# A change to a kernel

A Trainium2 kernel in raw Bass. Each change is traced through the code before it is run; then its result is given, and at the end why.

## The inputs

From the reference program:

~~~python
kernel_name = 'mk_xattn_seq_d1_seqx_r4_2f63df'
_drawn_inputs = setup_inputs
def setup_inputs(seed: int=0):
    np.random.seed(seed)
    _w = jnp.asarray
    def _rec_inputs():
        import jax
        import jax.numpy as jnp
        _rk = jax.random.key(seed)
        x = -0.0003929 + 0.9999 * jax.random.normal(jax.random.fold_in(_rk, 1), (8, 512, 256), jnp.float32)
        _lenS = 512 - jax.random.randint(jax.random.fold_in(_rk, 7), (8,), 0, max(1, 512 // 4) + 1, jnp.int32)
        _lenS2 = 512 - jax.random.randint(jax.random.fold_in(_rk, 8), (8,), 0, max(1, 512 // 4) + 1, jnp.int32)
        _ctx_1024P = jax.random.normal(jax.random.fold_in(_rk, 11), (8, 16, 256), jnp.float32)
        _ctx_1024c = jax.random.dirichlet(jax.random.fold_in(_rk, 511), 0.3 * jnp.ones((16,), jnp.float32), (8, 512))
        _ctx_1024t = jnp.einsum('bsk,bkd->bsd', _ctx_1024c, _ctx_1024P)
        _ctx_1024t = _ctx_1024t * jax.lax.rsqrt(jnp.mean(jnp.square(_ctx_1024t)) + 1e-12) * 0.953939
        ctx_1024 = 0.000227908 + 0.99994 * (_ctx_1024t + 0.3 * jax.random.normal(jax.random.fold_in(_rk, 611), (8, 512, 256), jnp.float32))
        itok_BxS_0_255 = jax.random.randint(jax.random.fold_in(_rk, 12), (8, 512), 0, 64, jnp.int32)
        return (x, ctx_1024, itok_BxS_0_255)
    x, ctx_1024, itok_BxS_0_255 = _rec_inputs()
    def _L0_xattn_setup():
        import jax, jax.numpy as jnp
        import numpy as np
        import math
        EPS_RMS = 1.1920929e-07
        EPS_DEN = 1e-06
        def rmsnorm(x, gamma):
            ms = jnp.mean(x * x, axis=-1, keepdims=True)
            return x * jax.lax.rsqrt(ms + EPS_RMS) * gamma
        key = jax.random.key(seed)
        ks = jax.random.split(key, 8)
        B, T, K, D = (4, 1024, 64, 256)
        x_tokens = jax.random.normal(ks[0], (B, T, D), dtype=jnp.float32)
        ctx = jax.random.normal(ks[1], (B, K, D), dtype=jnp.float32)
        idx = jnp.sort(jax.random.randint(ks[2], (B, T), 0, K), axis=-1)
        s = 1.0 / math.sqrt(D)
        Wq = jax.random.normal(ks[3], (D, D), dtype=jnp.float32) * s
        Wk = jax.random.normal(ks[4], (D, D), dtype=jnp.float32) * s
        Wv = jax.random.normal(ks[5], (D, D), dtype=jnp.float32) * s
        Wo = jax.random.normal(ks[6], (D, D), dtype=jnp.float32) * s
        return {'x_tokens': x_tokens, 'ctx': ctx, 'ctx_index_per_token': idx, 'gamma_q': jnp.ones((D,), jnp.float32), 'gamma_kv': jnp.ones((D,), jnp.float32), 'Wq': Wq, 'Wk': Wk, 'Wv': Wv, 'Wo': Wo}
    _L0_xattn_all = _L0_xattn_setup()
    _L0_xattn_in = {k: v for k, v in _L0_xattn_all.items() if k in ('gamma_q', 'gamma_kv', 'Wq', 'Wk', 'Wv', 'Wo')}
    del _L0_xattn_all
    return {'x': x, 'ctx_1024': ctx_1024, 'itok_BxS_0_255': itok_BxS_0_255, 'L0_xattn_gamma_q': _L0_xattn_in['gamma_q'], 'L0_xattn_gamma_kv': _L0_xattn_in['gamma_kv'], 'L0_xattn_Wq': _L0_xattn_in['Wq'], 'L0_xattn_Wk': _L0_xattn_in['Wk'], 'L0_xattn_Wv': _L0_xattn_in['Wv'], 'L0_xattn_Wo': _L0_xattn_in['Wo']}
def setup_inputs(seed=0):
    import zlib
    import numpy as np
    out = dict(_drawn_inputs(seed))
    spreads = {'L0_xattn_gamma_q': (1.0, 0.2), 'L0_xattn_gamma_kv': (1.0, 0.2)}
    factors = {}
    for name, (base, spread) in spreads.items():
        noise = np.random.default_rng([zlib.crc32(name.encode()), seed]).standard_normal(out[name].shape)
        drawn = base * np.exp(spread * noise) if base else spread * noise
        out[name] = jnp.asarray(drawn.astype(out[name].dtype))
    for name, factor in factors.items():
        out[name] = (out[name] * factor).astype(out[name].dtype)
    return out
~~~

## The kernel

This version passes the check below. Parts that the changes do not touch are left out, as marked.

~~~python
from contextlib import ExitStack
import concourse.bass as bass
from concourse import mybir
F32 = mybir.dt.float32
F32R = mybir.dt.float32r
I32 = mybir.dt.int32
ALU = mybir.AluOpType
ACT = mybir.ActivationFunctionType
AX = mybir.AxisListType
B, S, D, H = 8, 512, 256, 16
HD = D // H
P = 128
KC = D // P
TPB = S // P
NT = B * TPB
NP = NT // 2
WIN = 3
BLK = 64
ROWS = BLK + WIN - 1
# ... lines 20 to 22 left out
SQ_SCALE = (HD * EPS_DEN / D) ** 0.5
DEN_LEAST = HD * EPS_DEN * EPS_RMS
AHEAD = 2
# ... lines 26 to 39 left out
    for sem, n in waits:
        eng.wait_ge(sem, n)
def over_batches(eng, body, alone=1):
    for b in range(alone):
        body(b)
    with eng.Fori(alone, B - AHEAD) as b:
        body(b)
    for b in range(B - AHEAD, B):
        body(b)
GROUPS = ((0,), (1,), (2, 3), (4, 5), (6, 7))
# ... lines 50 to 55 stand in the diff
            return stack.enter_context(nc.sbuf_tensor(name, shape, dt))
        def pb(name, shape):
            return stack.enter_context(nc.psum_tensor(name, shape, F32))
        def sem(name):
            return stack.enter_context(nc.semaphore(name))
        wq_hl = sb("wq_hl", [P, 2, KC, D], F32R)
        wkv_hl = sb("wkv_hl", [P, 2, KC, 2 * D], F32R)
        wo_hl = sb("wo_hl", [P, 2, KC, D], F32R)
        gamma_sb = sb("gamma_sb", [P, 2, KC])
        gq_sb = gamma_sb[:, 0, :]
# ... lines 66 to 89 left out
        x_sb = sb("x_sb", [P, NT, D])
# ... lines 91 to 124 left out
        score = sb("score", [P, 2, 2 * WIN * H])
        w_raw = sb("w_raw", [P, 2 * WIN * H])
        den = sb("den", [P, 2, H])
        den_max = sb("den_max", [P, 2, H])
        den_inv = sb("den_inv", [P, 2, H])
        w_sb = sb("w_sb", [P, 2, 2 * WIN * H])
        v_sb = sb("v_sb", [P, 2, 2 * WIN * D])
        wv = sb("wv", [P, 2, 2 * WIN * D])
        aT_hl = sb("aT_hl", [P, 2, 2, 2, KC, P], F32R)
        o_sb = sb("o_sb", [P, 2, 2 * D])
# ... lines 135 to 138 left out
        w_tile = by_tile(w_sb)
        v_tile = by_tile(v_sb)
        wv_tile = by_tile(wv)
        o_tile = by_tile(o_sb)
        spread_i32 = wv[:, 0, 0:S].bitcast(I32)
        wo_raw = wv[:, 1, 0:KC * D].rearrange("p (k n) -> p k n", k=KC)
        wq_raw = v_tile[:, TPB - 1, 0:KC * D].rearrange("p (k n) -> p k n", k=KC)
        wkv_raw = o_sb[:, :, :].rearrange("p t d -> p (t d)").rearrange("p (k n) -> p k n", k=KC)
# ... lines 147 to 156 left out
        a_ps = pb("a_ps", [P, 512])
        o_ps = pb("o_ps", [P, 512])
# ... lines 159 to 161 left out
        first_keys = (a_ps[:, 0:D], o_ps[:, 0:D], kv_ps[:, 0:D])
        first_values = (v_ps[:, 0, 0:D], v_ps[:, 1, 0:D], a_ps[:, D:2 * D])
        shifted_ps = q_ps[:, 384:384 + WIN]
        last_banks = (a_ps, v_ps[:, 0, :])
        rect_ps = q_ps[:, 0:2 * WIN * H]
        den_ps = q_ps[:, 128:128 + 2 * H].rearrange("p (t h) -> p t h", t=2)
        inv_ps = q_ps[:, 192:192 + 2 * H].rearrange("p (t h) -> p t h", t=2)
# ... lines 169 to 178 left out
        norm_ps = [bank[0:rows, at:at + 2 * B].rearrange("r (n u) -> r n u", n=2)
                   for bank, rows, at in ((q_ps, ROWS, 256), (o_ps, P, 256))]
# ... lines 181 to 251 left out
        rectified = sem("rectified")
        squared = sem("squared")
        summed = sem("summed")
        bounded = sem("bounded")
        inverted = sem("inverted")
        pair_w = sem("pair_w")
        pair_wv = sem("pair_wv")
        pair_aT = sem("pair_aT")
        pair_ahigh = sem("pair_ahigh")
        pair_asplit = sem("pair_asplit")
# ... lines 262 to 267 stand in the diff
        last_ahigh = [sem(f"last_ahigh{s}") for s in range(2)]
        last_asplit = [sem(f"last_asplit{s}") for s in range(2)]
        last_o = [sem(f"last_o{s}") for s in range(2)]
        prior_res = sem("prior_res")
        last_res = [sem(f"last_res{s}") for s in range(2)]
        xT_high = sem("xT_high")
        xT_split = sem("xT_split")
        idx_loaded = sem("idx_loaded")
        ctx_squared = sem("ctx_squared")
        onehot_ready = sem("onehot_ready")
# ... lines 278 to 297 left out
        x_batch = x_sb[:, :, :].rearrange("p (b i) d -> p b i d", i=TPB)
        def weigh_tile(engine, i):
            return engine.tensor_tensor(
                wv_tile[:, i % 2, :].rearrange("p (a d) -> p a d", d=HD), v_tile[:, i, :].rearrange("p (a d) -> p a d", d=HD),
                w_tile[:, i, :].unsqueeze(2).to_broadcast([P, WIN * H, HD]), ALU.mult)
        def a_bank(t):
            return (a_ps, q_ps)[t % 2]
        def o_bank(t):
            return (o_ps, kv_ps)[t % 2]
# ... lines 307 to 322 left out
        def _(sp):
# ... lines 324 to 338 left out
            sp.dma_start(cT[:, AHEAD:B, :],
                         ctx_cols[AHEAD:B, 1].rearrange("b p k r -> p b (k r)")).then_inc(ctx_loaded, 16)
            sp.dma_start(wo_raw[:, :, :], wo).then_inc(wo_here, 16)
            def place_table(u, slot):
                dst = table[:, slot, :, :]
                for j in range(WIN):
                    sp.dma_start(dst[0:BLK, j, :].bitcast(F32), kv_hi[j:j + BLK, :].bitcast(F32)).then_inc(table_loaded, 16)
                sp.wait_ge(lo_ready, u + 1)
                for j in range(WIN):
                    sp.dma_start(dst[BLK:P, j, :].bitcast(F32), kv_lo[j:j + BLK, :].bitcast(F32)).then_inc(table_loaded, 16)
# ... lines 349 to 354 stand in the diff
                    sp.wait_ge(cols_split, g + 1)
                    load_columns(g + 2)
                def place_rows(b, n, src, half, here):
                    at = BLK * (b % 2) if n > 1 else 0
                    for j in range(WIN):
                        if n == 1:
                            to, frm = slice(half, half + BLK), slice(j, j + BLK)
                        else:
                            first, end = (1, BLK) if j == 0 else (0, BLK) if j == 1 else (0, BLK - 1)
                            to, frm = slice(half + first, half + end), slice(at + first + j - 1, at + end + j - 1)
                        sp.dma_start(table[to, b, j, :].bitcast(F32), src[frm, :].bitcast(F32)).then_inc(here, 16)
# ... lines 366 to 399 left out
                sp.dma_start(out[B - 1][:, 0:2, :], x_sb[:, NT - 4:NT - 2, :]).then_inc(stored, 16)
                sp.wait_ge(last_res[1], 1)
                sp.dma_start(out[B - 1][:, 3:4, :], x_sb[:, NT - 1:NT, :]).then_inc(stored, 16)
# ... lines 403 to 450 left out
        def _(pool):
# ... lines 452 to 458 left out
            for j in range(WIN):
                last = nc.gpsimd.affine_select(out=shift[:, j, :].rearrange("p (h r) -> p h r", h=2),
# ... lines 461 to 463 left out
            last.then_inc(shift_ready, 1)
# ... lines 465 to 470 left out
            def near():
                def square_contexts():
                    pool.wait_ge(ctx_first, 16)
                    pool.wait_ge(ctx_loaded, 16)
                    for n in range(AHEAD, EDGE):
                        last = nc.gpsimd.tensor_tensor(two_columns(two_sq[:, n - AHEAD]), two_contexts(n), two_contexts(n),
                                                       ALU.mult)
                    last.then_inc(cT_squared, 1)
                    edges = edge_columns.unsqueeze(2).to_broadcast([P, KC, P // B, B])
                    nc.gpsimd.tensor_tensor(edge_sq[:, :, :].rearrange("p k (n u) -> p k n u", u=B), edges, edges,
                                            ALU.mult).then_inc(cT_squared, 1)
                def columns_low(g):
                    pool.wait_ge(cols_high, g + 1)
                    nc.gpsimd.tensor_tensor(xT_hl[:, g % 2, 1].rearrange("p s k t -> p (s k t)"),
                                            xT[:, g % 2].rearrange("p s k t -> p (s k t)"),
                                            xT_hl[:, g % 2, 0].rearrange("p s k t -> p (s k t)").bitcast(F32),
                                            ALU.subtract).then_inc(cols_split, 1)
                def weigh(g):
                    pool.wait_ge(tile_v_copied, 2 * g + 2)
                    if g >= 2:
                        pool.wait_ge(pair_aT, g - 1)
                    pool.wait_ge(pair_w, g + 1)
# ... lines 493 to 499 stand in the diff
                        pool.wait_ge(tile_v_copied, NT - 2)
                        pool.wait_ge(pair_aT, NP - 3)
                        pool.wait_ge(pair_w, NP - 1)
                    return nc.gpsimd.tensor_tensor(
                        wv[:, 0, s * n:(s + 1) * n].rearrange("p (a d) -> p a d", d=HD),
                        v_sb[:, 0, s * n:(s + 1) * n].rearrange("p (a d) -> p a d", d=HD),
                        w_sb[:, 0, s * WIN * H:(s + 1) * WIN * H].unsqueeze(2).to_broadcast([P, WIN * H, HD]), ALU.mult)
                def weigh_last():
                    n = WIN * D
                    pool.wait_ge(tile_v_copied, NT - 1)
                    pool.wait_ge(pair_aT, NP - 2)
                    pool.wait_ge(pair_w, NP)
                    nc.gpsimd.tensor_tensor(
                        wv[:, 1, 0:n].rearrange("p (a d) -> p a d", d=HD),
                        v_sb[:, 1, 0:n].rearrange("p (a d) -> p a d", d=HD),
                        w_sb[:, 1, 0:WIN * H].unsqueeze(2).to_broadcast([P, WIN * H, HD]),
# ... lines 516 to 523 stand in the diff
                split_wo()
                for g in range(NP):
                    if g + 2 < NP:
                        columns_low(g + 2)
                    if g == NP - 1:
                        weigh_prior(0).then_inc(prior_wv, 1)
# ... lines 530 to 535 stand in the diff
                residual(NP - 3)
            def other():
                def split_columns(t, i):
                    pool.wait_ge(xT_high, t + 1)
                    nc.gpsimd.tensor_tensor(xT_hl[:, i // 2, 1, i % 2], xT[:, i // 2, i % 2],
                                            xT_hl[:, i // 2, 0, i % 2].bitcast(F32), ALU.subtract).then_inc(xT_split, 1)
                def residual(t, i):
                    pool.wait_ge(o_copied, t + 1)
                    nc.gpsimd.tensor_tensor(x_sb[:, t, :], o_tile[:, i % TPB, :], x_sb[:, t, :], ALU.add).then_inc(res_ready, 1)
                split_columns(0, 0)
# ... lines 546 to 568 left out
        def _(act):
# ... lines 570 to 574 left out
            def ctx_sqrt(g, slots, rows=ROWS):
                act.wait_ge(ctx_var, g + 1)
                nc.scalar.activation(c_root_all[0:rows, slots], c_var_all[0:rows, slots], ACT.Sqrt).then_inc(ctx_root, 1)
            def wkv_hi(k):
                act.wait_ge(wkv_here[k], 16)
                act.wait_ge(gamma_here, 16)
                nc.scalar.activation(wkv_hl[:, 0, k, :], wkv_raw[:, k, :], ACT.Copy,
                                     scale=gkv_sb[:, k:k + 1]).then_inc(wkv_high, 1)
            def wq_hi():
                act.wait_ge(wq_here, 16)
                for k in range(KC):
                    last = nc.scalar.activation(wq_hl[:, 0, k, :], wq_raw[:, k, :], ACT.Copy, scale=gq_sb[:, k:k + 1])
                last.then_inc(wq_high, 1)
            def near():
                def context_high(u):
                    if u == 1:
                        nc.scalar.activation(cT_hl[:, 0, :, :].rearrange("p k r -> p (k r)"), cT[:, u, :],
                                             ACT.Copy).then_inc(cT_high, 1)
# ... lines 593 to 596 left out
                    nc.scalar.activation(two_columns(cT_two[:, 0]), two_contexts(u), ACT.Copy).then_inc(cT_high, 1)
                def edge_columns_high():
                    act.wait_ge(ctx_first, 16)
                    act.wait_ge(ctx_loaded, 16)
                    nc.scalar.activation(edge_hl[:, 0, :, :], edge_columns, ACT.Copy).then_inc(edge_high, 1)
                def edge_rows_high():
                    act.wait_ge(edge_done, 1)
                    act.wait_ge(ctx_rms, 2)
                    nc.scalar.activation(edge_hi, edge_ps, ACT.Copy, scale=c_rms_all[0:B, EDGE:EDGE + 1]).then_inc(
                        edge_hi_ready, 1)
                def context_root_square(g, slots, rows=ROWS):
                    act.wait_ge(rms_step, 4 * g + 1)
                    nc.scalar.activation(norm_ps[g][:, 0, 0:slots.stop - slots.start], c_r0_all[0:rows, slots],
                                         ACT.Square).then_inc(rms_step, 1)
                def kv_high(u):
# ... lines 612 to 616 left out
                    rows = ROWS if u == 1 else P
                    nc.scalar.activation(kv_hi[0:rows, :], kv_ps[0:rows, :], ACT.Copy,
                                         scale=c_rms_all[0:rows, u:u + 1]).then_inc(hi_ready, 1)
                def first_columns_high(j):
                    act.wait_ge(ctx_first, 16)
                    nc.scalar.activation(first_hl[:, 0, j, :, :].rearrange("p k (h r) -> p k h r", h=2),
                                         first_cT[:, :, j:j + BLK].unsqueeze(2).to_broadcast([P, KC, 2, BLK]),
                                         ACT.Copy).then_inc(first_cT_high, 1)
                def first_keys_high(j):
                    act.wait_ge(first_k_ready, j + 1)
                    act.wait_ge(first_rms_ready, 1)
                    nc.scalar.activation(table[:, 0, j, 0:D], first_keys[j], ACT.Copy,
                                         scale=first_rms[:, j:j + 1]).then_inc(first_k_high, 1)
                def first_values_high(j):
                    act.wait_ge(*((kv_ready, 1) if j == WIN - 1 else (first_v_ready, j + 1)))
                    nc.scalar.activation(table[:, 0, j, D:2 * D], first_values[j], ACT.Copy,
                                         scale=first_rms[:, j:j + 1]).then_inc(
                        hi_ready if j == WIN - 1 else first_v_high, 1)
                def columns_high(g):
# ... lines 636 to 638 left out
                    nc.scalar.activation(xT_hl[:, g % 2, 0].rearrange("p s k t -> p (s k t)"),
                                         xT[:, g % 2].rearrange("p s k t -> p (s k t)"), ACT.Copy).then_inc(cols_high, 1)
# ... lines 641 to 646 left out
                def query_copy(g):
# ... lines 648 to 650 left out
                    nc.scalar.activation(q_sb[:, g % 2, :], q_ps[:, :], ACT.Copy).then_inc(pair_q, 1)
# ... lines 652 to 660 left out
                def values_copy(g, s):
                    n = WIN * D
                    act.wait_ge(tile_v, 2 * g + s + 1)
                    if g >= 2:
                        act.wait_ge(pair_wv, g - 1)
                    nc.scalar.activation(v_sb[:, g % 2, s * n:(s + 1) * n], v_win[:, 0:n], ACT.Copy).then_inc(tile_v_copied, 1)
                def square_tokens(g, s):
# ... lines 668 to 673 left out
                    nc.scalar.activation(x_sq[:, :], x_sb[:, t, :], ACT.Square, scale=SQ_SCALE,
                                         accum_out=x_ss[:, g % 2, s:s + 1]).then_inc(x_squared, 1)
                def attention_high(g, bank=a_ps):
                    act.wait_ge(pair_aT, g + 1)
                    if g >= 2:
                        act.wait_ge(pair_o, g - 1)
                    nc.scalar.activation(aT_hl[:, g % 2, 0].rearrange("p s k t -> p (s k t)"), bank[:, :],
                                         ACT.Copy).then_inc(pair_ahigh, 1)
                def attention_high_last(s):
                    act.wait_ge(last_aT[s], 1)
                    act.wait_ge(pair_o, NP - 2)
                    nc.scalar.activation(aT_hl[:, 1, 0, s].rearrange("p k t -> p (k t)"), k_ps[:, s, 0:D],
                                         ACT.Copy).then_inc(last_ahigh[s], 1)
                def copy_out(g):
# ... lines 688 to 694 stand in the diff
                        act.wait_ge(spread_done, b - 1)
                    nc.scalar.activation(spread_st[:, b % 2, :], spread_row[:, :], ACT.Copy,
                                         scale=batch_is[:, b:b + 1]).then_inc(spread_st_ready, 1)
                act.wait_ge(ctx_first, 16)
                nc.scalar.activation(cT_sq[:, 0:AHEAD, :, :].rearrange("p u k r -> p (u k r)"),
                                     cT[:, 0:AHEAD, :].rearrange("p u n -> p (u n)"), ACT.Square).then_inc(cT_squared, 1)
                for j in range(WIN):
                    first_columns_high(j)
                wkv_hi(0)
                ctx_sqrt(0, slice(0, AHEAD))
# ... lines 705 to 728 left out
                columns_high(3)
                make_onehot(1)
                values_copy(0, 1)
                square_tokens(1, 0)
                ctx_sqrt(1, slice(AHEAD, EDGE + 1), P)
                query_copy(2)
                values_copy(1, 0)
                square_tokens(1, 1)
                rectify(1)
                context_root_square(1, slice(AHEAD, EDGE + 1), P)
# ... lines 739 to 747 stand in the diff
                spread_columns(2)
                query_copy(3)
                square_tokens(2, 1)
                rectify(2)
                for g in range(3, NP):
                    copy_out(g - 3)
                    if g + 2 < NP:
                        columns_high(g + 2)
                    values_copy(g, 0)
                    square_tokens(g, 0)
                    attention_high(g - 2)
# ... lines 759 to 773 left out
                attention_high(NP - 2, kv_ps)
# ... lines 775 to 778 left out
                act.dma_start(out[B - 1][:, 2:3, :], x_sb[:, NT - 2:NT - 1, :]).then_inc(stored, 16)
            def other():
                def ctx_square(u, slot, loads):
# ... lines 782 to 784 left out
                    nc.scalar.activation(c_sq[:, :], c_rows[0:ROWS, slot, :], ACT.Square,
                                         accum_out=c_ss[:, slot:slot + 1]).then_inc(ctx_squared, 1)
                def ctx_high(u, slot):
                    if not is_first(u):
                        act.wait_ge(kv_ready, u)
                    nc.scalar.activation(cT_hl[:, 0, :, :].rearrange("p k r -> p (k r)"), cT[:, slot, :],
                                         ACT.Copy).then_inc(cT_high, 1)
                def kv_high(g, u, slot):
# ... lines 793 to 796 left out
                    nc.scalar.activation(kv_hi[0:ROWS, :], kv_ps[0:ROWS, :], ACT.Copy,
                                         scale=c_rms[:, slot:slot + 1]).then_inc(hi_ready, 1)
                def columns_high(t, i, loads):
                    act.wait_ge(xT_loaded[i // 2], loads)
                    nc.scalar.activation(xT_hl[:, i // 2, 0, i % 2], xT[:, i // 2, i % 2], ACT.Copy).then_inc(xT_high, 1)
                def attention_high(t, i, bank=a_ps):
                    act.wait_ge(aT_ready, t + 1)
                    nc.scalar.activation(aT_hl[:, 0, 0, i % 2].rearrange("p k t -> p (k t)"), bank[:, 0:D],
                                         ACT.Copy).then_inc(aT_high, 1)
                def copy_out(t, i):
                    act.wait_ge(o_ready, t + 1)
                    nc.scalar.activation(o_tile[:, i % TPB, :], o_ps[:, 0:D], ACT.Copy).then_inc(o_copied, 1)
# ... lines 809 to 813 left out
                def square_tokens(b, i):
# ... lines 815 to 821 left out
                    nc.scalar.activation(x_sq[:, :], x_sb[:, t, :], ACT.Square, scale=SQ_SCALE,
                                         accum_out=x_ss[:, i // 2, i % 2:i % 2 + 1]).then_inc(x_squared, 1)
                def body(b):
# ... lines 825 to 830 left out
                    for i in range(TPB):
                        t = TPB * b + i
                        if not is_first(b):
                            attention_high(t - LAG, i)
# ... lines 835 to 837 left out
                        nc.scalar.activation(q_tile[:, i % 2, :], q_ps[:, 0:D], ACT.Copy).then_inc(q_copied, 1)
# ... lines 839 to 848 left out
                        nc.scalar.activation(v_tile[:, i, :], v_win[:, 0:WIN * D], ACT.Copy).then_inc(v_copied, 1)
# ... lines 850 to 854 left out
                for t in range(NT - LAG, NT):
                    attention_high(t, t, a_bank(t))
            either(act, near, other)
        @block.vector
        def _(dve):
# ... lines 860 to 873 left out
            nc.vector.tensor_scalar(minus_row[:, :], row_and[:, :], -1.0, None, ALU.mult)
# ... lines 875 to 878 left out
            nc.vector.tensor_scalar(slope[:, :], group_of[:, :], 2.0, None, ALU.mult).then_inc(spread_step, 1)
            nc.vector.tensor_scalar(offset[:, :], group_of[:, :], 1.0, -1.0, ALU.mult, ALU.add).then_inc(spread_step, 1)
            dve.wait_ge(col_ready, 2)
            nc.vector.tensor_scalar(batch_i32[:, :], batch_i32[:, :], 31, None, ALU.bitwise_and).then_inc(spread_step, 1)
            nc.vector.scalar_tensor_tensor(one_less[:, :], row_of[:, :], minus_row[:, :], ones[:, 0:1], ALU.mult,
                                           ALU.add).then_inc(spread_step, 1)
            dve.wait_ge(spread_step, 4)
            nc.vector.tensor_scalar(batch_is[:, :], batch_i32[:, :], 0.0, None, ALU.is_equal).then_inc(spread_step, 1)
            for u in range(2):
                last = nc.vector.tensor_scalar(spread_row[:, u * BLK:(u + 1) * BLK], col_i32[:, :], slope[:, :],
                                               offset[:, :], ALU.mult, ALU.add)
            last.then_inc(spread_step, 1)
            def ctx_variance(g, slots, sums, rows=ROWS):
                if not is_first(g):
                    dve.wait_ge(ctx_rms, g)
                nc.vector.tensor_scalar(c_var_all[0:rows, slots], sums, 1.0 / D, EPS_RMS, ALU.mult, ALU.add).then_inc(ctx_var, 1)
            def wkv_low(k):
                dve.wait_ge(wkv_high, k + 1)
                nc.vector.scalar_tensor_tensor(wkv_hl[:, 1, k, :], wkv_raw[:, k, :], gkv_sb[:, k:k + 1],
                                               wkv_hl[:, 0, k, :].bitcast(F32), ALU.mult, ALU.subtract).then_inc(wkv_split, 1)
            def wq_low(k):
                dve.wait_ge(wq_high, 1)
                nc.vector.scalar_tensor_tensor(wq_hl[:, 1, k, :], wq_raw[:, k, :], gq_sb[:, k:k + 1],
                                               wq_hl[:, 0, k, :].bitcast(F32), ALU.mult, ALU.subtract).then_inc(wq_split, 1)
            def context_low(u, slot):
                dve.wait_ge(cT_high, u)
                nc.vector.tensor_tensor(cT_hl[:, 1, :, :].rearrange("p k r -> p (k r)"), cT[:, slot, :],
                                        cT_hl[:, 0, :, :].rearrange("p k r -> p (k r)").bitcast(F32),
                                        ALU.subtract).then_inc(cT_split, 1)
            def kv_low(u, slot):
                dve.wait_ge(hi_ready, u + 1)
                nc.vector.scalar_tensor_tensor(kv_lo[0:ROWS, :], kv_ps[0:ROWS, :], c_rms[:, :].unsqueeze(2)[:, slot, :],
                                               kv_hi[0:ROWS, :].bitcast(F32), ALU.mult, ALU.subtract).then_inc(lo_ready, 1)
            def near():
                def first_columns_low(j):
                    dve.wait_ge(first_cT_high, j + 1)
                    nc.vector.tensor_tensor(
                        first_hl[:, 1, j, :, :].rearrange("p k (h r) -> p k h r", h=2),
                        first_cT[:, :, j:j + BLK].unsqueeze(2).to_broadcast([P, KC, 2, BLK]),
                        first_hl[:, 0, j, :, :].rearrange("p k (h r) -> p k h r", h=2).bitcast(F32),
                        ALU.subtract).then_inc(first_cT_split, 1)
                def first_keys_low(j):
                    dve.wait_ge(first_k_high, j + 1)
                    nc.vector.scalar_tensor_tensor(
                        table[BLK:P, 0, j, 0:D], first_keys[j][BLK:P, :], first_rms[BLK:P, j:j + 1],
                        table[BLK:P, 0, j, 0:D].bitcast(F32), ALU.mult, ALU.subtract).then_inc(first_k_low, 1)
                def first_values_low(j):
                    dve.wait_ge(*((hi_ready, 1) if j == WIN - 1 else (first_v_high, j + 1)))
                    return nc.vector.scalar_tensor_tensor(
                        table[BLK:P, 0, j, D:2 * D], first_values[j][BLK:P, :], first_rms[BLK:P, j:j + 1],
                        table[BLK:P, 0, j, D:2 * D].bitcast(F32), ALU.mult, ALU.subtract)
# ... lines 930 to 933 left out
                def rows_low(n):
                    dve.wait_ge(hi_ready, n + 1)
                    nc.vector.scalar_tensor_tensor(kv_lo[:, :], kv_ps[:, :], c_rms_all[:, n:n + 1], kv_hi[:, :].bitcast(F32),
                                                   ALU.mult, ALU.subtract).then_inc(lo_ready, 1)
# ... lines 938 to 941 left out
                def edge_rows_low():
                    dve.wait_ge(edge_hi_ready, 1)
                    nc.vector.scalar_tensor_tensor(edge_lo, edge_ps, c_rms_all[0:B, EDGE:EDGE + 1], edge_hi.bitcast(F32),
                                                   ALU.mult, ALU.subtract).then_inc(edge_lo_ready, 1)
                def ctx_norms(g, slots, rows):
                    square_of, fix = (norm_ps[g][:, n, 0:slots.stop - slots.start] for n in range(2))
                    def guess():
                        dve.wait_ge(ctx_root, g + 1)
                        nc.vector.reciprocal(c_r0_all[0:rows, slots], c_root_all[0:rows, slots]).then_inc(rms_step, 1)
                    def near_one():
                        dve.wait_ge(rms_step, 4 * g + 2)
                        nc.vector.tensor_tensor(c_vr_all[0:rows, slots], square_of, c_var_all[0:rows, slots], ALU.mult).then_inc(rms_step, 1)
                    def correction():
                        dve.wait_ge(rms_step, 4 * g + 3)
                        nc.vector.tensor_scalar(fix, c_vr_all[0:rows, slots], -0.5, 1.5, ALU.mult, ALU.add).then_inc(rms_step, 1)
                    def corrected():
                        dve.wait_ge(rms_step, 4 * g + 4)
                        nc.vector.tensor_tensor(c_rms_all[0:rows, slots], c_r0_all[0:rows, slots], fix, ALU.mult).then_inc(ctx_rms, 1)
                    return guess, near_one, correction, corrected
                def sums(g):
                    dve.wait_ge(squared, g + 1)
                    nc.vector.tensor_reduce(den_ps, w_raw[:, :].rearrange("p (t j h) -> p t h j", t=2, j=WIN),
                                            AX.X, ALU.add).then_inc(summed, 1)
                def bound(g):
                    dve.wait_ge(summed, g + 1)
                    dve.wait_ge(x_squared, 2 * g + 2)
                    nc.vector.scalar_tensor_tensor(den_max[:, :, :], x_ss[:, g % 2, :].unsqueeze(2).to_broadcast([P, 2, H]),
                                                   DEN_LEAST, den_ps, ALU.add, ALU.max).then_inc(bounded, 1)
# ... lines 970 to 972 left out
                def normalize(g):
                    dve.wait_ge(inverted, g + 1)
                    if g >= 2:
                        dve.wait_ge(pair_wv, g - 1)
                    nc.vector.tensor_tensor(
                        w_sb[:, g % 2, :].rearrange("p (t j h) -> p t j h", t=2, j=WIN),
                        w_raw[:, :].rearrange("p (t j h) -> p t j h", t=2, j=WIN),
                        inv_ps.unsqueeze(2).to_broadcast([P, 2, WIN, H]), ALU.mult).then_inc(pair_w, 1)
                def product(g, s):
# ... lines 982 to 985 left out
                    nc.vector.tensor_tensor(
                        prod[:, s, :].rearrange("p (j d) -> p j d", j=WIN),
                        k_win[:, 0:WIN * D].rearrange("p (j d) -> p j d", j=WIN),
                        q_sb[:, g % 2, s * D:(s + 1) * D].unsqueeze(1).to_broadcast([P, WIN, D]),
                        ALU.mult).then_inc(tile_prod, 1)
                def reduce(g):
                    dve.wait_ge(tile_prod, 2 * g + 2)
                    nc.vector.tensor_reduce(score[:, g % 2, :],
                                            prod[:, :, :].rearrange("p s n -> p (s n)").rearrange("p (a d) -> p a d", d=HD),
                                            AX.X, ALU.add).then_inc(scored, 1)
                def reduce_tile(g, s):
                    dve.wait_ge(tile_prod, 2 * g + s + 1)
                    n = WIN * H
                    return nc.vector.tensor_reduce(score[:, g % 2, s * n:(s + 1) * n],
                                                   prod[:, s, :].rearrange("p (a d) -> p a d", d=HD), AX.X, ALU.add)
                def attention_low(g, bank=a_ps):
# ... lines 1002 to 1008 left out
                                            aT_hl[:, 1, 0, s].rearrange("p k t -> p (k t)").bitcast(F32),
                                            ALU.subtract).then_inc(last_asplit[s], 1)
                def weigh_last():
                    n = WIN * D
                    dve.wait_ge(tile_v, NT)
                    dve.wait_ge(pair_aT, NP - 2)
                    dve.wait_ge(pair_w, NP)
                    nc.vector.tensor_tensor(
                        wv[:, 1, n:2 * n].rearrange("p (a d) -> p a d", d=HD),
# ... lines 1018 to 1023 stand in the diff
                    nc.vector.tensor_tensor(rows, o_ps[:, :], rows, ALU.add).then_inc(prior_res, 1)
                def residual_last(s):
                    t = NT - 2 + s
                    dve.wait_ge(last_o[s], 1)
                    nc.vector.tensor_tensor(x_sb[:, t, :], last_banks[s][:, 0:D], x_sb[:, t, :],
                                            ALU.add).then_inc(last_res[s], 1)
                def spread_rows():
                    dve.wait_ge(spread_here, 32)
                    dve.wait_ge(spread_zero, 1)
                    nc.vector.scalar_tensor_tensor(spread_mv[0:B, :], spread_i32[0:B, :], 1.0, spread_i32[0:B, :],
                                                   ALU.mult, ALU.mult).then_inc(spread_ready, 1)
# ... lines 1035 to 1076 left out
                ctx_variance(1, slice(AHEAD, EDGE + 1), o_ps[:, AHEAD:EDGE + 1], P)
                reduce(1)
                norms[0]()
                product(2, 0)
                for step in norms[1:]:
                    step()
                weights(1)
                edge_rows_low()
                product(2, 1)
                attention_low(0)
                reduce(2)
                context_step(2)
                for g in range(3, NP - 1):
# ... lines 1090 to 1095 stand in the diff
                    if u is not None:
                        context_step(u)
                product(NP - 1, 0)
                sums(NP - 2)
                bound(NP - 2)
                invert(NP - 2)
                normalize(NP - 2)
                reduce_tile(NP - 1, 0)
                product(NP - 1, 1)
                reduce_tile(NP - 1, 1).then_inc(scored, 1)
# ... lines 1106 to 1117 left out
            def other():
                def ctx_norms(g, slots):
# ... lines 1120 to 1122 left out
                    def its_square():
                        dve.wait_ge(rms_step, 4 * g + 1)
                        nc.vector.tensor_tensor(c_r0sq[:, slots], c_r0[:, slots], c_r0[:, slots], ALU.mult).then_inc(rms_step, 1)
                    def near_one():
                        dve.wait_ge(rms_step, 4 * g + 2)
                        nc.vector.tensor_tensor(c_vr[:, slots], c_r0sq[:, slots], c_var[:, slots], ALU.mult).then_inc(rms_step, 1)
                    def correction():
                        dve.wait_ge(rms_step, 4 * g + 3)
                        nc.vector.tensor_scalar(c_fix[:, slots], c_vr[:, slots], -0.5, 1.5, ALU.mult, ALU.add).then_inc(rms_step, 1)
                    def corrected():
                        dve.wait_ge(rms_step, 4 * g + 4)
                        nc.vector.tensor_tensor(c_rms[:, slots], c_r0[:, slots], c_fix[:, slots], ALU.mult).then_inc(ctx_rms, 1)
                    return guess, its_square, near_one, correction, corrected
                def make_onehots(t, t_in):
                    if not is_first(t):
                        dve.wait_ge(v_ready, t)
                    for c, blk in enumerate(BLOCKS):
                        last = nc.vector.tensor_scalar(onehot[:, c, :], idx_tiles[:, t_in, :], float(BLK * blk), row_of[:, :],
                                                       ALU.subtract, ALU.is_equal)
                    last.then_inc(onehot_ready, 1)
                def attention_low(t, i, bank=a_ps):
# ... lines 1144 to 1147 left out
                def residual(t):
                    dve.wait_ge(o_ready, t + 1)
                    nc.vector.tensor_tensor(x_sb[:, t, :], o_bank(t)[:, 0:D], x_sb[:, t, :], ALU.add).then_inc(end_ready, 1)
                def weights(b, i):
# ... lines 1152 to 1156 left out
                    def square():
                        dve.wait_ge(score_ready, t)
                        nc.vector.scalar_tensor_tensor(raw, score_tile[:, both, :], 0.0, score_tile[:, both, :],
                                                       ALU.max, ALU.mult).then_inc(squared_ready, 1)
                    def sums():
                        dve.wait_ge(squared_ready, pair + 1)
                        nc.vector.tensor_reduce(den[:, :, :], raw.rearrange("p t (j h) -> p t h j", j=WIN),
                                                AX.X, ALU.add).then_inc(den_step, 1)
                    def bound():
                        dve.wait_ge(den_step, 3 * pair + 1)
                        dve.wait_ge(x_squared, t)
                        nc.vector.scalar_tensor_tensor(den_max[:, :, :], x_ss[:, at // 2, :].unsqueeze(2).to_broadcast([P, 2, H]),
                                                       DEN_LEAST, den[:, :, :], ALU.add, ALU.max).then_inc(den_step, 1)
# ... lines 1170 to 1172 left out
                    def normalize():
                        dve.wait_ge(den_step, 3 * pair + 3)
                        nc.vector.tensor_tensor(
                            w_tile[:, both, :].rearrange("p t (j h) -> p t j h", j=WIN),
                            raw.rearrange("p t (j h) -> p t j h", j=WIN),
                            den_inv[:, :, :].unsqueeze(2).to_broadcast([P, 2, WIN, H]), ALU.mult).then_inc(w_ready, 1)
# ... lines 1179 to 1184 left out
                def body(b):
# ... lines 1186 to 1194 left out
                    for i in range(TPB):
# ... lines 1196 to 1208 left out
                        nc.vector.tensor_tensor(
                            prod[:, i % 2, :].rearrange("p (j d) -> p j d", j=WIN),
                            k_win[:, 0:WIN * D].rearrange("p (j d) -> p j d", j=WIN),
                            q_tile[:, i % 2, :].unsqueeze(1).to_broadcast([P, WIN, D]), ALU.mult).then_inc(prod_ready, 1)
                        steps[4]()
                        dve.wait_ge(prod_ready, t + 1)
                        nc.vector.tensor_reduce(score_tile[:, i, :], prod[:, i % 2, :].rearrange("p (a d) -> p a d", d=HD),
                                                AX.X, ALU.add).then_inc(score_ready, 1)
# ... lines 1217 to 1232 left out
        def _(pe):
# ... lines 1234 to 1241 left out
            def project(to, columns, weights_hl, which=range(len(PARTS))):
                for n in which:
                    x, y = PARTS[n]
                    for k in range(KC):
                        last = nc.tensor.matmul(to, columns[:, x, k, :], weights_hl[:, y, k, :],
                                                start=(n == 0 and k == 0), stop=(n == len(PARTS) - 1 and k == KC - 1))
                return last
            def near():
                def sum_squares(first, end, group, bank, n):
                    pe.wait_ge(cT_squared, group + 1)
                    for u in range(first, end):
                        for k in range(KC):
                            last = nc.tensor.matmul(bank[0:ROWS, u * n:(u + 1) * n], cT_sq[:, u, k, :], ones[:, 0:n],
                                                    start=(k == 0), stop=(k == KC - 1))
                    last.then_inc(squares_summed, 1)
                def sum_group_squares():
                    pe.wait_ge(cT_squared, 3)
                    for n in range(AHEAD, EDGE + 1):
                        for k in range(KC):
                            cols = edge_sq[:, k, :] if n == EDGE else two_sq[:, n - AHEAD, k, :]
                            last = nc.tensor.matmul(o_ps[:, n:n + 1], cols, ones[:, 0:1], start=(k == 0), stop=(k == KC - 1))
                    last.then_inc(squares_summed, 1)
# ... lines 1264 to 1267 left out
                def first_products(to, j, at, which):
                    for n in which:
                        x, y = PARTS[n]
                        for k in range(KC):
                            last = nc.tensor.matmul(to, first_hl[:, x, j, k, :], wkv_hl[:, y, k, at:at + D],
                                                    start=(n == 0 and k == 0),
                                                    stop=(n == len(PARTS) - 1 and k == KC - 1))
                    return last
# ... lines 1276 to 1283 left out
                def kv_project(u):
                    pe.wait_ge(cT_split, u)
                    if u == 1:
                        last = project(kv_ps[0:ROWS, :], cT_hl, wkv_hl)
                    else:
# ... lines 1289 to 1292 left out
                        last = project(kv_ps[:, :], cT_two, wkv_hl)
                    last.then_inc(kv_ready, 1)
                def query(g):
# ... lines 1296 to 1300 left out
                    for s in range(2):
                        last = project(q_ps[:, s * D:(s + 1) * D], xT_hl[:, g % 2, :, s], wq_hl)
                    last.then_inc(q_done, 1)
                def gather(b, i, to, at, done):
                    for j in range(WIN):
                        last = nc.tensor.matmul(to[:, j * D:(j + 1) * D], onehot_near[:, b % 2, i * P:(i + 1) * P],
                                                table[:, b, j, at:at + D], start=True, stop=True)
                    last.then_inc(done, 1)
# ... lines 1309 to 1315 left out
                        else:
                            pe.wait_ge(table_here[b - 1], 32 * WIN)
                        if b == 2:
                            pe.wait_ge(rows_zeroed, 32)
                            pe.wait_ge(edge_here, 32)
                    if t > 0:
                        pe.wait_ge(tile_prod, t)
                    gather(b, i, k_win, 0, tile_k)
                def values(g, s):
                    t = 2 * g + s
# ... lines 1326 to 1335 stand in the diff
                    return last
                def transpose_prior():
                    for s in range(2):
                        pe.wait_ge(*((prior_wv, 1) if s == 0 else (pair_wv, NP - 1)))
                        last = transpose_tile(kv_ps[:, s * D:(s + 1) * D], 0, s)
                    last.then_inc(pair_aT, 1)
                def transpose_sum(g):
                    pe.wait_ge(pair_wv, g + 1)
# ... lines 1344 to 1355 stand in the diff
                sum_squares(0, AHEAD, 0, k_win, 1)
                keep_warm(3, v_win)
                pe.wait_ge(wkv_high, KC)
                for j in range(WIN):
                    pe.wait_ge(first_cT_split, j + 1)
                    first_products(first_keys[j], j, 0, [0, 1])
                pe.wait_ge(wkv_split, KC)
                for j in range(WIN):
                    first_products(first_keys[j], j, 0, [2]).then_inc(first_k_ready, 1)
                pe.wait_ge(ctx_rms, 1)
                pe.wait_ge(shift_ready, 1)
                for j in range(WIN):
                    last = nc.tensor.matmul(shifted_ps[:, j:j + 1], shift[0:ROWS, j, :], c_rms[:, 0:1], start=True, stop=True)
                last.then_inc(shifted, 1)
# ... lines 1370 to 1429 left out
            def other():
                def gather(i, to, at, done):
                    for j in range(WIN):
                        for c in range(NBLK):
                            last = nc.tensor.matmul(to[:, j * D:(j + 1) * D], onehot[:, c, :], table[:, c, j, at:at + D],
                                                    start=(c == 0), stop=(c == NBLK - 1))
                    last.then_inc(done, 1)
                def transpose_sum(t, i, to=a_ps):
# ... lines 1438 to 1443 left out
                    for k in range(KC):
                        for j in range(WIN):
                            last = nc.tensor.matmul(to[:, k * P:(k + 1) * P],
                                                    wv_tile[:, i % 2, j * D + k * P:j * D + (k + 1) * P],
                                                    ident[:, :], start=(j == 0), stop=(j == WIN - 1), is_transpose=True)
                    last.then_inc(aT_ready, 1)
                def project_out(t, i, to=o_ps):
# ... lines 1451 to 1453 left out
                    project(to[:, 0:D], aT_hl[:, 0, :, i % 2], wo_hl).then_inc(o_ready, 1)
# ... lines 1455 to 1493 left out
def kernel(x, ctx_1024, itok_BxS_0_255, L0_xattn_gamma_q, L0_xattn_gamma_kv, L0_xattn_Wq, L0_xattn_Wk, L0_xattn_Wv,
# ... lines 1495 to 1499 left out
    wq, wk, wv, wo = (np.asarray(w) for w in (L0_xattn_Wq, L0_xattn_Wk, L0_xattn_Wv, L0_xattn_Wo))
# ... lines 1501 to 1510 left out
    arrays = {
        "x_rows": x_rows, "x_cols": x_cols, "ctx_rows": blocks, "ctx_cols": ctx_cols, "idx_cols": idx_cols,
        "idx_all": idx.reshape(P, NT), "gammas": np.stack([gq, gkv]).reshape(2, KC, P).transpose(2, 0, 1),
        "wq": chunked(wq.T), "wkv": chunked(np.concatenate([wk.T, wv.T], axis=1)), "wo": chunked(wo.T),
# ... lines 1515 to 1522 left out
~~~

## The check

Each version is built for the chip and then run in the instruction-level simulator with its race detector on. The run must end, and the outputs must be finite and agree with the reference within bounds. A version can fail by a data race, a semaphore race, a deadlock, NaN or inf, wrong values, a read of memory that it has not written, or a refusal by the build. The simulator fills memory that was never written with NaN and refuses most reads of bytes that still belong to an earlier tile. The race detector takes semaphore waits and drains, with what follows from them, as order. Queue order serves between TensorE's matmuls and transposes, except in the row-tile case below; on another engine it does not order a compute instruction's write after an earlier compute instruction's read, whatever the distance. It also counts as data races, when nothing orders them, two engines on one PSUM bank and 32-partition quadrant, reads included; two matmuls from different row tiles of one tiling mode into one bank and quadrant; and two Pool instructions in which different Q7 cores both read or both write the same 16 partitions, the cores being counted from each operand's start partition. A wait on an engine's compute instruction covers its earlier compute instructions. Most reads of SBUF or PSUM bytes last written under another tensor's name are refused, padding included.

## Change 1, to the kernel above

~~~diff
--- before.py
+++ after.py
@@ -50,6 +50,10 @@
 EDGE = len(GROUPS)
 def made_in(g):
     return {0: 1, 2: 2, 4: 3, 8: 4}.get(g)
+def shares(g):
+    return g < NP - 4
+def adds(g):
+    return g < NP - 3
 def window_attention(nc, x_rows, x_cols, ctx_rows, ctx_cols, idx_cols, idx_all, gammas, wq, wkv, wo, out):
     with ExitStack() as stack:
         def sb(name, shape, dt=F32):
@@ -262,6 +266,8 @@
         pair_o = sem("pair_o")
         pair_copied = sem("pair_copied")
         pair_res = sem("pair_res")
+        weighed = sem("weighed")
+        half_res = sem("half_res")
         prior_wv = sem("prior_wv")
         last_wv = [sem(f"last_wv{s}") for s in range(2)]
         last_aT = [sem(f"last_aT{s}") for s in range(2)]
@@ -349,6 +355,8 @@
             def near():
                 def store(g):
                     sp.wait_ge(pair_res, g + 1)
+                    if shares(g):
+                        sp.wait_ge(half_res, g + 1)
                     sp.dma_start(out[g // 2][:, 2 * (g % 2):2 * (g % 2) + 2, :],
                                  x_sb[:, 2 * g:2 * g + 2, :]).then_inc(stored, 16)
                 for g in range(2):
@@ -493,7 +501,12 @@
                     nc.gpsimd.tensor_tensor(
                         wv[:, g % 2, :].rearrange("p (a d) -> p a d", d=HD),
                         v_sb[:, g % 2, :].rearrange("p (a d) -> p a d", d=HD),
-                        w_sb[:, g % 2, :].unsqueeze(2).to_broadcast([P, 2 * WIN * H, HD]), ALU.mult).then_inc(pair_wv, 1)
+                        w_sb[:, g % 2, :].unsqueeze(2).to_broadcast([P, 2 * WIN * H, HD]),
+                        ALU.mult).then_inc(weighed if adds(g) else pair_wv, 1)
+                def add_windows(g):
+                    pool.wait_ge(weighed, g + 1)
+                    nc.gpsimd.tensor_tensor(wv[:, g % 2, 0:D], wv[:, g % 2, 0:D], wv[:, g % 2, D:2 * D],
+                                            ALU.add).then_inc(pair_wv, 1)
                 def weigh_prior(s):
                     n = WIN * D
                     if s == 0:
@@ -516,8 +529,9 @@
                         ALU.mult).then_inc(last_wv[0], 1)
                 def residual(g):
                     pool.wait_ge(pair_copied, g + 1)
-                    rows = x_sb[:, 2 * g:2 * g + 2, :].rearrange("p i d -> p (i d)")
-                    nc.gpsimd.tensor_tensor(rows, o_sb[:, g % 2, :], rows, ALU.add).then_inc(pair_res, 1)
+                    n = 1 if shares(g) else 2
+                    rows = x_sb[:, 2 * g:2 * g + n, :].rearrange("p i d -> p (i d)")
+                    nc.gpsimd.tensor_tensor(rows, o_sb[:, g % 2, 0:n * D], rows, ALU.add).then_inc(pair_res, 1)
                 columns_low(0)
                 square_contexts()
                 columns_low(1)
@@ -530,6 +544,8 @@
                         weigh_prior(1).then_inc(pair_wv, 1)
                     elif g >= 1:
                         weigh(g - 1)
+                        if adds(g - 1):
+                            add_windows(g - 1)
                     if g >= 3:
                         residual(g - 3)
                 weigh_last()
@@ -688,7 +704,8 @@
                     act.wait_ge(pair_o, g + 1)
                     if g >= 2:
                         act.wait_ge(pair_res, g - 1)
-                    nc.scalar.activation(o_sb[:, g % 2, :], o_ps[:, :], ACT.Copy).then_inc(pair_copied, 1)
+                    n = D if shares(g) else 2 * D
+                    nc.scalar.activation(o_sb[:, g % 2, 0:n], o_ps[:, 0:n], ACT.Copy).then_inc(pair_copied, 1)
                 def spread_columns(b):
                     act.wait_ge(spread_step, 6)
                     if b >= 2:
@@ -739,9 +756,9 @@
                 edge_rows_high()
                 values_copy(1, 1)
                 columns_high(4)
+                attention_high(0)
                 values_copy(2, 0)
                 square_tokens(2, 0)
-                attention_high(0)
                 kv_high(2)
                 context_high(3)
                 values_copy(2, 1)
@@ -1018,6 +1035,10 @@
                         v_win[:, 0:n].rearrange("p (a d) -> p a d", d=HD),
                         w_sb[:, 1, WIN * H:2 * WIN * H].unsqueeze(2).to_broadcast([P, WIN * H, HD]),
                         ALU.mult).then_inc(last_wv[1], 1)
+                def residual_half(g):
+                    dve.wait_ge(pair_o, g + 1)
+                    nc.vector.tensor_tensor(x_sb[:, 2 * g + 1, :], o_ps[:, D:2 * D], x_sb[:, 2 * g + 1, :],
+                                            ALU.add).then_inc(half_res, 1)
                 def residual_prior():
                     rows = x_sb[:, NT - 4:NT - 2, :].rearrange("p i d -> p (i d)")
                     dve.wait_ge(pair_o, NP - 1)
@@ -1090,6 +1111,8 @@
                     product(g, 0)
                     weights(g - 1)
                     product(g, 1)
+                    if shares(g - 3):
+                        residual_half(g - 3)
                     attention_low(g - 2)
                     reduce(g)
                     u = made_in(g)
@@ -1326,10 +1349,10 @@
                     if t > 0:
                         pe.wait_ge(tile_v_copied, t)
                     gather(t // TPB, t % TPB, v_win, D, tile_v)
-                def transpose_tile(to, slot, s):
+                def transpose_tile(to, slot, s, windows=range(WIN)):
                     at = s * WIN * D
                     for k in range(KC):
-                        for j in range(WIN):
+                        for j in windows:
                             last = nc.tensor.matmul(to[:, k * P:(k + 1) * P],
                                                     wv[:, slot, at + j * D + k * P:at + j * D + (k + 1) * P],
                                                     ident[:, :], start=(j == 0), stop=(j == WIN - 1), is_transpose=True)
@@ -1344,12 +1367,15 @@
                     if g >= 1:
                         pe.wait_ge(pair_asplit, g)
                     for s in range(2):
-                        last = transpose_tile(a_ps[:, s * D:(s + 1) * D], g % 2, s)
+                        windows = (0, 2) if adds(g) and s == 0 else range(WIN)
+                        last = transpose_tile(a_ps[:, s * D:(s + 1) * D], g % 2, s, windows)
                     last.then_inc(pair_aT, 1)
                 def project_out(g):
                     pe.wait_ge(pair_asplit, g + 1)
                     if g >= 1:
                         pe.wait_ge(pair_copied, g)
+                        if shares(g - 1):
+                            pe.wait_ge(half_res, g)
                     for s in range(2):
                         last = project(o_ps[:, s * D:(s + 1) * D], aT_hl[:, g % 2, :, s], wo_hl)
                     last.then_inc(pair_o, 1)
~~~

### Trace

1. The hunks, in order (NT = 32, NP = 16, D = 256, WIN = 3).
- `shares(g)`: true for g = 0..11. `adds(g)`: true for g = 0..12.
- New semaphores `weighed`, `half_res`.
- SP `store`: extra wait on `half_res`.
- Pool `weigh`: increments `weighed` or `pair_wv`. New `add_windows` works on `wv[:, g % 2, 0:2D]`.
- Pool `residual`: one row of `x_sb` and half of an `o_sb` slot when shared.
- Pool loop: calls `add_windows(g - 1)`.
- ACT `copy_out`: reads half of `o_ps` when shared.
- ACT prologue: `attention_high(0)` moves before `values_copy(2, 0)` and `square_tokens(2, 0)`.
- DVE `residual_half(g)`: reads `o_ps[:, D:2*D]`, updates row 2g+1 of `x_sb`, increments `half_res`. It is called in the loop between `product(g, 1)` and `attention_low(g - 2)`.
- PE `transpose_tile` takes a window list; `project_out` waits on `half_res`.

2. Does `pair_wv` keep its count? The Pool loop runs `weigh(g-1)` for g = 1..14, so pairs 0..13. Pairs 0..12 raise `weighed` to 1..13, and `add_windows` then raises `pair_wv` to 1..13. Pair 13 has `adds` false, so `weigh` raises `pair_wv` to 14. `weigh_prior(1)` raises it to 15 = NP - 1, which `transpose_prior` awaits. The count holds.

3. Is the sum right? Tile s = 0 lies at columns 0..767 of the slot, with windows at 0, 256 and 512. `add_windows` puts window 0 + window 1 into window 0. `transpose_tile` with `(0, 2)` starts the group at j == 0 and stops at j == 2. Window 1 is skipped, its value already being in window 0. Tile s = 1 keeps all three. `transpose_prior` uses the default range, and its weighing has no addition. The values agree.

4. Could a Q7 core read stale `wv`? `pool.wait_ge(weighed, g + 1)` stands between the two Pool instructions, and all operands start at partition 0. The output equals the first input exactly, so elements do not cross. For slot reuse, `weigh(2)` waits `pair_aT` >= 1, after pair 0 was transposed. These SBUF operands are legal on Pool.

5. Are the halves covered? For g = 0, ACT copies `o_ps[:, 0:256]`, Pool adds it to row 0, and DVE adds `o_ps[:, 256:512]` to row 1. For g = 11 the same holds for rows 22 and 23. For g = 12, `copy_out` and `residual` take all 512 columns. The DVE loop `range(3, NP - 1)` runs g = 3..14, so `residual_half` covers 0..11, and `half_res` ends at 12. `store(11)` waits 12, and `store(12)` does not wait on it.

6. Does DVE write `x_sb` row 2g+1 while ACT still squares it? `bound(g)` waited `x_squared` >= 2g+2 in an earlier `weights(g)`, so the squares are done. Pool writes another row. `store` waits on both semaphores, so the DMA reads finished rows.

7. Can PE overwrite `o_ps` too early? `project_out(1)` waits `pair_copied` >= 1 and `half_res` >= 1; `project_out(12)` waits `half_res` >= 12 since `shares(11)` is true. Both readers are covered. Is there a cycle? In iteration g, `residual_half(g-3)` precedes `attention_low(g-2)`, and `project_out(g-2)` needs both. `project_out(g-3)` needs `half_res` g-3, produced in DVE iteration g-1. No cycle appears here.

8. Does moving `attention_high(0)` block ACT? It waits `pair_aT` >= 1, hence `pair_wv` >= 1, hence `weigh(0)` with `tile_v_copied` >= 2 and `pair_w` >= 1. Pool first needs `columns_high(3)`, which stands earlier in ACT. `values_copy(0, 1)` is earlier too. A cycle would require PE to issue `values(2, 1)`, waiting `tile_v_copied` >= 5, ahead of `transpose_sum(0)`. The PE schedule is left out, so this stays a small open risk.

9. Who reads the `o_ps` bank? `o_ps = pb("o_ps", [P, 512])` is 512 fp32, exactly one 2 KiB bank. ACT does `act.wait_ge(pair_o, g + 1)` and reads `o_ps[:, 0:n]`. DVE does `dve.wait_ge(pair_o, g + 1)` and reads `o_ps[:, D:2 * D]`. Both cover all four quadrants. The Trainium skill's PSUM page states that two engines on one bank and quadrant collide even at disjoint columns, reads against reads included. So the two reads need an order between them.

10. Is `copy_out(0)` ordered against `residual_half(0)` through other waits? `copy_out(0)` opens ACT iteration g = 3. Before `residual_half(0)`, DVE runs `product(3, 0)`, `weights(2)` and `product(3, 1)`.
- `weights(2)` needs `x_squared` >= 6, met by `square_tokens(2, 1)`, and `squared` >= 3, with `rectify(2)`; both calls precede the ACT loop.
- The q for pair 3 comes from `query_copy(3)`, also before the loop.
- `attention_low(1)` would need `attention_high(1)`, which follows `copy_out(0)`, but it stands after `residual_half(0)`.
- Pool's `columns_low(5)` follows ACT's `columns_high(5)`, but it leads to `weigh(2)` and `transpose_sum(2)`, which nothing printed before `residual_half(0)` awaits.
- The opposite order fails too: `copy_out(0)` waits only `pair_o` (the `pair_res` wait begins at g = 2), and nothing printed makes it wait on `half_res`.

11. Could PE supply the order by another route? `product(3, 1)` uses `k_win`, filled by the keys gather for tile 7, whose printed wait is `pe.wait_ge(tile_prod, t)`. Only if PE issued `values(3, 1)`, which waits `tile_v_copied` >= 7 from `values_copy(3, 0)`, before that gather would `copy_out(0)` be covered. That schedule is left out, as are the first waits of `product`. The added lines themselves contain no `pair_copied` wait on DVE; `pair_copied` is awaited by Pool and by PE for the next projection.

12. A middle trip, g = 8: ACT `copy_out(5)` and DVE `residual_half(5)` both start from `pair_o` >= 6. `weights(7)` needs ACT work from ACT iteration 7 (`x_squared` >= 16), which precedes `copy_out(5)`. The gap is the same. The last shared trip, g = 14, repeats it for pair 11.

13. Weighing: the window sum, counts, halves and `o_ps` reuse all close. The first and strongest fault is the unordered pair of reads of the `o_ps` bank by ACT and DVE, from pair 0 on. The printed lines give no path between them, and only a particular unseen PE order would supply one. A deadlock from the moved `attention_high(0)` ranks far behind. The forecast is a data race by PSUM bank conflict.

Verdict before the run: it fails with a data race (chance of passing: 27 in 100).

### Result

The version failed with a data race.

~~~text
PsumBankConflict: PSUM bank conflict (core 0): DVE READ(o_ps) and the earlier Activation READ(o_ps) both use PSUM bank 6, partitions 0-31, and nothing orders them: the earlier instruction is Activation instruction #63 and engine DVE is only synchronized with Activation instructions through #62.
Prior Instruction I-1329 : ACT Activation wait:S[pair_o]>=1 out=[dt.float32@o_sb_set:[[1024, 128], [1, 256]]] in=[dt.float32@o_ps_set:[[512, 128], [1, 256]], 0, 1, 0] func=ActivationFunctionType.Copy  update:S[pair_copied]++1
Current Instruction I-2697 : DVE TensorTensor wait:S[pair_o]>=1 out=[dt.float32@x_sb_set+256:[[8192, 128], [1, 256]]] in=[dt.float32@o_ps_set+256:[[512, 128], [1, 256]], dt.float32@x_sb_set+256:[[8192, 128], [1, 256]]] op=AluOpType.add  update:S[half_res]++1
~~~

## Trying a fix

Steps 9 and 10 found this: DVE I-2697, `residual_half(0)`, and ACT I-1329, `copy_out(0)`, both read bank 6 after only `pair_o` >= 1. DVE knows Activation through #62; the copy is #63. DVE must await `pair_copied`, which itself follows `pair_o`.

~~~diff
--- before.py
+++ after.py
@@ -1037,5 +1037,5 @@
                         ALU.mult).then_inc(last_wv[1], 1)
                 def residual_half(g):
-                    dve.wait_ge(pair_o, g + 1)
+                    dve.wait_ge(pair_copied, g + 1)
                     nc.vector.tensor_tensor(x_sb[:, 2 * g + 1, :], o_ps[:, D:2 * D], x_sb[:, 2 * g + 1, :],
                                             ALU.add).then_inc(half_res, 1)
~~~

`copy_out(g)` raises `pair_copied` to g + 1 after its own `pair_o` wait, so the new wait covers both the ACT read and the matmuls. The next copy cannot run early, since `project_out(g + 1)` awaits `half_res`. The new risk is a cycle: DVE now waits for ACT's loop head, whose printed needs lie in earlier DVE work. Left-out ACT lines, or a second fault hidden so far, remain the smaller danger. Chance of passing: 88 in 100.

The patched version passed the check.

The pass confirms that `copy_out` and `residual_half` no longer conflict and that the new wait closes no deadlock in the simulator; the patched version was not run on a chip. The patch cures the fault: DVE's read of a pair's half of `o_ps` now comes after ACT's read of the other half. "DVE must await `pair_copied`" is too strong: the bank needs an order, and a wait by ACT on `half_res` would give one too, but that wait was not run and its freedom from a cycle rests partly on left-out lines. The moved `attention_high(0)` was not tested alone.

## Why change 1 failed

The deciding rule is the Trainium skill's, on its PSUM page: ScalarE and VectorE reads of one bank and quadrant collide, disjoint columns included, with an error and mostly wrong data. Before the change DVE did not touch pair 0's half: `copy_out` took all 512 columns and Pool added from `o_sb`. A run on a chip would be harmed whenever the two reads overlap in time; none was made.

The trace in hindsight. The forecast was right, and steps 9 and 10 decided it. Step 11 left open an order through the unseen PE schedule; the message settles that for pair 0. Step 8 left a deadlock doubt on the moved `attention_high(0)`, resting on left-out PE lines; the patched version keeps that move and passes, so the doubt is settled for the check. Step 12's middle and last trips are not named by the message and remain likely.

To carry over. When a change lets a second engine read or write part of a PSUM tile, check that waits, direct or through other instructions, order the two engines' accesses wherever they share a bank and quadrant; a common wait on the producer does not order two readers against each other.
